# A change to a kernel

A Trainium2 kernel in raw Bass. Each change is traced through the code before it is run; then its result is given, and at the end why.

## The inputs

From the reference program:

~~~python
kernel_name = 'mk_conv_preact_d2_conv_nchw384_r2_940166'
~~~

The reference program's inputs, by name, type and shape:

~~~text
x: float32 [32, 192, 56, 56]
L0_conv_weight: float32 [192, 1, 31, 31]
L0_conv_bias_term: float32 [192]
L1_conv_weight_coord: float32 [1, 4, 2]
L1_conv_radius: float32 [1, 4, 1, 1]
L1_conv_weights: float32 [1, 192, 4]
~~~

## The kernel

This version passes the check below. Parts that the changes do not touch are left out, as marked.

~~~python
from contextlib import ExitStack
import concourse.bass as bass
from concourse import mybir
ALU = mybir.AluOpType
ACT = mybir.ActivationFunctionType
AX_X = mybir.AxisListType.X
F32 = mybir.dt.float32
F32R = mybir.dt.float32r
P = 128
B, C, H, W = 32, 192, 56, 56
GROUPS = 32
CG = C // GROUPS
BANDS = 4
HB = 16
HB_LAST = H - (BANDS - 1) * HB
RUN = HB * W
HALF = RUN // 2
HALVES = H * W // HALF
M = 2 * H
JW = W // 2
N = JW * B
BANK = 512
JH = JW // 2
WP = W + 2
JE = JH + 1
N_X = 2 * JE * B
N_OP = N_X + JE * B
CP = 96
CT = C // CP
K1, K2 = 31, 11
POINTS = 4
EPS = 1e-5
X_RING = 4
H_RING = 3
P_RING = 2
T_RING = 2
AHEAD = 2
FIRST, SECOND = 1, 2
PATTERN = ([(FIRST, 0), (FIRST, 1)] + [x for c in range(CG - 2) for x in ((SECOND, c), (FIRST, c + 2))]
           + [(SECOND, CG - 2), (SECOND, CG - 1)])
SLOTS = len(PATTERN)
FIRST_SLOTS = [s for s in range(SLOTS) if PATTERN[s][0] == FIRST]
SECOND_SLOTS = [s for s in range(SLOTS) if PATTERN[s][0] == SECOND]
NORM_STEPS = 24
class Filter:
    def __init__(self, K, first_pair):
        self.K = K
        self.pad = K // 2
        self.first_pair = first_pair
        self.offset = -1 - 2 * first_pair
        self.d0 = -((self.pad + self.offset + 1) // 2)
        self.D = (self.pad - self.offset + 1) // 2 - self.d0 + 1
        assert self.d0 % 2 == 0 and self.D % 2 == 0
        self.ms = range(self.d0 // 2, self.d0 // 2 + self.D // 2)
# ... lines 55 to 64 left out
        self.padded = self.L * self.period + self.margin * self.cell
    def taps(self, parity_in, parity_out):
        rest = parity_in - parity_out + self.offset + self.pad
        column = rest % 2
        return column, (column - rest) // 2 - self.d0, len(range(column, self.K, 2))
    def products(self):
        even, odd = (0, JE), (JE, JH)
        x0, x1 = (even, odd) if self.first_pair == 0 else (odd, even)
        return [
            (x0[0], 0, x0[1], JH + 1, [(m, 2 * m - self.d0) for m in self.ms]),
            (x1[0], self.first_pair, x1[1], JH, [(m, 2 * m + 1 - self.d0) for m in self.ms]),
            (2 * JE, -1, JE, JH, [(m, self.D + m - self.ms[0]) for m in self.ms]),
        ]
def slots(i):
    if isinstance(i, int) and i == 0:
        return FIRST_SLOTS
    if isinstance(i, int) and i == GROUPS:
        return SECOND_SLOTS
    return list(range(SLOTS))
def job(i, s):
    if isinstance(i, int) and i == 0:
        return FIRST_SLOTS.index(s)
    if isinstance(i, int) and i == GROUPS:
        return SLOTS * i - CG + SECOND_SLOTS.index(s)
    return i * SLOTS + (s - CG)
def channel(i, s):
    conv, c = PATTERN[s]
    return conv, (i if conv == FIRST else i - 1), c
def ring(i, s, size):
    return job(i if isinstance(i, int) else 1, s) % size
def later(i, s, k):
    here = slots(i)
    at = here.index(s) + k
    if at < len(here):
        return i, here[at]
    if isinstance(i, int) and i == GROUPS:
        return None
    return i + 1, slots(i + 1)[at - len(here)]
def earlier(i, s):
    here = slots(i)
    if s != here[0]:
        return i, here[here.index(s) - 1]
    if isinstance(i, int) and i == 0:
        return None
    return i - 1, slots(i - 1)[-1]
MEASURED = {0: [0], 1: [1], 3: [2, 3], 5: [4, 5]}
NORM1_SLOT = FIRST_SLOTS[-1]
def norm2_slot(i):
    if isinstance(i, int) and i in (0, GROUPS):
        return None
    if isinstance(i, int) and i == GROUPS - 1:
        return SLOTS - AHEAD
    return SLOTS - 1
def norm2_ordinal(i):
    return 2 * GROUPS - 1 if isinstance(i, int) and i == GROUPS - 1 else i * 2 + 2
def positive(value):
    return not isinstance(value, int) or value > 0
def conv_norm_kernel(nc, x, weight1, bias, coord, radius, weight2, out):
    f1, f2 = Filter(K1, -1), Filter(K2, 0)
    with ExitStack() as ctx:
        def sb(name, shape, dt=F32):
            return ctx.enter_context(nc.sbuf_tensor(name, shape, dt))
        def sem(name):
            return ctx.enter_context(nc.semaphore(name))
        raw = sb("raw", [P, X_RING, CG * RUN])
        scratch = sb("scratch", [P, HB * WP])
        xt = sb("xt", [P, B + N_X])
        xs = sb("xs", [P, JE * B])
        x_hi = sb("x_hi", [P, H_RING, N_OP], F32R)
        x_lo = sb("x_lo", [P, H_RING, N_OP], F32R)
        p0 = sb("p0", [P, (JH + 1) * B])
        p1 = sb("p1", [P, JH * B])
        yt = sb("yt", [P, N])
        toep1 = sb("toep1", [P, T_RING, f1.block], F32R)
        toep2 = sb("toep2", [P, T_RING, f2.block], F32R)
        bias_all = sb("bias_all", [P, C])
        part1 = sb("part1", [P, 2, CG, 6])
        part2 = sb("part2", [P, 2, CG, 6])
        norm1 = sb("norm1", [P, 2])
        norm2 = sb("norm2", [P, 2])
# ... lines 145 to 147 left out
        small = sb("small", [B, 8])
# ... lines 149 to 157 left out
        acc = ctx.enter_context(nc.psum_tensor("acc", [P, P_RING, 3, BANK], F32))
        padded1 = nc.dram_tensor("padded1", [C, 2, f1.padded], F32)
        padded2 = nc.dram_tensor("padded2", [C, 2, f2.padded], F32)
        x_landed = sem("x_landed")
# ... lines 162 to 165 left out
        bufs_zeroed = sem("bufs_zeroed")
        area_zeroed = sem("area_zeroed")
        acc_zeroed = sem("acc_zeroed")
        last_band_zeroed = sem("last_band_zeroed")
        toep_zeroed = sem("toep_zeroed")
# ... lines 171 to 175 left out
        parts1_ready = sem("parts1_ready")
        parts2_ready = sem("parts2_ready")
        norm_chain = sem("norm_chain")
        var_ready = sem("var_ready")
        std_ready = sem("std_ready")
        xn_ready = sem("xn_ready")
        xt_ready = sem("xt_ready")
        xs_ready = sem("xs_ready")
        hi_ready = sem("hi_ready")
        lo_ready = sem("lo_ready")
        lo_sums_ready = sem("lo_sums_ready")
        conv_done = sem("conv_done")
        p01_done = sem("p01_done")
        p01_copied = sem("p01_copied")
        even_ready = sem("even_ready")
        odd_rest_ready = sem("odd_rest_ready")
        odd_ready = sem("odd_ready")
        y_ready = sem("y_ready")
        residual_added = sem("residual_added")
# ... lines 195 to 215 left out
        STAGES = [[(f1, 0, 0)], [(f1, 1, 0)], [(f2, 0, 0), (f2, 1, 2)]]
        LAID = [2 * sum(len(x) for x in STAGES[:k + 1]) for k in range(len(STAGES))]
        STORED = [2 + x for x in LAID]
        def x0_x1(tile):
            return tile.rearrange("p (j s b) -> p s j b", s=2, b=B)
        def apart(tile):
            return tile[:, 0:N_X].rearrange("p (s j b) -> p s j b", s=2, b=B)
        padded_image = scratch[:].rearrange("p (h w) -> p h w", w=WP)
        image = padded_image[:, :, 1:1 + W]
        def raw_rows(g, c):
            return raw_channel(g, c).rearrange("p (h w) -> p h w", w=W)
        def raw_channel(g, c):
            return raw[:, g % X_RING, c * RUN:(c + 1) * RUN]
# ... lines 229 to 235 left out
        def blocks(tile):
            return tile.rearrange("p h (j e) -> p j h e", e=2)
# ... lines 238 to 299 left out
            def iteration(i):
                first = isinstance(i, int) and i == 0
                for s in slots(i):
                    n = job(i, s)
                    if positive(n):
                        sp.wait_ge(conv_done, n)
                        next_toeplitz(*earlier(i, s))
                    if first:
                        filters_and_first_loads(n)
                    if s == 1 and not (isinstance(i, int) and i < 2):
                        sp.wait_ge(residual_added, job(i, 0))
                        store(i - 2, CG // 2, CG)
                    if s == 4 and not (isinstance(i, int) and i + 2 >= GROUPS):
                        if positive(i - 1):
                            sp.wait_ge(out_stored, (i - 1) * (16 * BANDS * 2))
                        sp.wait_ge(x_landed, (i + 2) * (16 * BANDS))
                        load_x(i + 2)
                    if s == SECOND_SLOTS[CG // 2 - 1] + 2 and not first:
                        sp.wait_ge(residual_added, job(i, s - 2) + 1)
                        store(i - 1, 0, CG // 2)
# ... lines 320 to 332 left out
        def _(pool):
            def zero_last_band(g0, g1):
                missing = raw[B * (BANDS - 1):P, g0:g1].rearrange("p g (c n) -> p (g c) n", n=RUN)[:, :, HALF:RUN]
                nc.gpsimd.memset(missing, 0.0).then_inc(last_band_zeroed, 1)
            nc.gpsimd.memset(area[:, area_size // 2:], 0.0).then_inc(area_zeroed, 1)
            pool.wait_ge(area_zeroed, 1)
            nc.gpsimd.memset(toep1[:].bitcast(F32), 0.0).then_inc(toep_zeroed, 1)
            nc.gpsimd.memset(toep2[:].bitcast(F32), 0.0).then_inc(toep_zeroed, 1)
            pool.wait_ge(toep_zeroed, 2)
            zero_last_band(0, 1)
            pool.wait_ge(last_band_zeroed, 1)
            zero_last_band(1, X_RING)
            pool.wait_ge(last_band_zeroed, 2)
            def combine(i, s):
                n = job(i, s)
                pool.wait_ge(p01_copied, n * 2 + 2)
                if positive(n):
                    pool.wait_ge(y_ready, n)
                nc.gpsimd.tensor_tensor(x0_x1(yt[:])[:, 0], p0[:, 0:JH * B].rearrange("p (j b) -> p j b", b=B),
                                        p1[:].rearrange("p (j b) -> p j b", b=B), ALU.add).then_inc(even_ready, 1)
                pool.wait_ge(even_ready, n + 1)
                nc.gpsimd.tensor_tensor(p1[:], p0[:, B:(JH + 1) * B], p1[:], ALU.add).then_inc(odd_rest_ready, 1)
            def add_pairs(i, s):
                n = job(i, s)
                pool.wait_ge(xt_ready, n + 1)
                if positive(n):
                    pool.wait_ge(lo_sums_ready, n)
                start = B if PATTERN[s][0] == FIRST else 0
                pairs = x0_x1(xt[:, start:start + N_X])
                nc.gpsimd.tensor_tensor(xs[:].rearrange("p (j b) -> p j b", b=B), pairs[:, 0], pairs[:, 1], ALU.add
                                        ).then_inc(xs_ready, 1)
            def low_sums(i, s):
                n = job(i, s)
                h = ring(i, s, H_RING)
                pool.wait_ge(hi_ready, n * 2 + 2)
                nc.gpsimd.tensor_tensor(x_lo[:, h, N_X:N_OP], xs[:], x_hi[:, h, N_X:N_OP].bitcast(F32), ALU.subtract
                                        ).then_inc(lo_sums_ready, 1)
            for s in slots(0)[:AHEAD]:
                add_pairs(0, s)
                low_sums(0, s)
            def iteration(i):
                for s in slots(i):
                    combine(i, s)
                    after = later(i, s, AHEAD)
                    if after:
                        add_pairs(*after)
                        low_sums(*after)
            iteration(0)
            with pool.Fori(1, GROUPS - 1) as i:
                iteration(i)
            iteration(GROUPS - 1)
            iteration(GROUPS)
        @block.scalar
        def _(act):
            def high_part(i, s):
                n = job(i, s)
                act.wait_ge(xt_ready, n + 1)
                if positive(n - (H_RING - 1)):
                    act.wait_ge(conv_done, n - (H_RING - 1))
                h = ring(i, s, H_RING)
                nc.scalar.activation(apart(x_hi[:, h, :]), x0_x1(xt[:, B:B + N_X]), ACT.Copy).then_inc(hi_ready, 1)
                act.wait_ge(xs_ready, n + 1)
                nc.scalar.activation(x_hi[:, h, N_X:N_OP], xs[:], ACT.Copy).then_inc(hi_ready, 1)
            def copy_products(i, s):
                n = job(i, s)
                act.wait_ge(p01_done, n + 1)
                if positive(n):
                    act.wait_ge(odd_ready, n)
                acc_n = acc[:, ring(i, s, P_RING)]
                nc.scalar.activation(p0[:], acc_n[:, 0, 0:(JH + 1) * B], ACT.Copy).then_inc(p01_copied, 1)
                nc.scalar.activation(p1[:], acc_n[:, 1, 0:JH * B], ACT.Copy).then_inc(p01_copied, 1)
            def root(f):
                act.wait_ge(var_ready, f + 1)
                nc.scalar.activation(small[:, 5:6], small[:, 4:5], ACT.Sqrt).then_inc(std_ready, 1)
            def filters_high(k):
                done = LAID[k] - 2 * len(STAGES[k])
                if k > 0:
                    act.wait_ge(padded_stored, 16 * STORED[k - 1])
                else:
                    act.wait_ge(area_zeroed, 1)
                for f, t, place in STAGES[k]:
                    for e in range(2):
                        done += 1
                        act.wait_ge(taps_laid, done)
                        dst = padded_rows(f, place + e, 0).bitcast(F32R)
                        nc.scalar.activation(dst[:, :, :, 0:f.D], work(f, e), ACT.Copy).then_inc(w_hi_ready, 1)
                        nc.scalar.activation(dst[:, :, :, f.D:f.L], work_sums(f), ACT.Copy).then_inc(w_hi_ready, 1)
            filters_high(0)
            root(0)
            for s in slots(0)[:AHEAD]:
                high_part(0, s)
            def iteration(i):
                peeled = isinstance(i, int)
                for s in slots(i):
                    copy_products(i, s)
                    if s == NORM1_SLOT and not (peeled and (i == 0 or i >= GROUPS - 1)):
                        root(i * 2 + 1)
                    if s == norm2_slot(i):
                        root(norm2_ordinal(i))
                    after = later(i, s, AHEAD)
                    if after:
                        high_part(*after)
                    if peeled and i == 0:
                        k = job(i, s)
                        if k == CG - 1 - AHEAD:
                            root(1)
                        if k in (0, 2):
                            filters_high(k // 2 + 1)
                        if k == CG - 1:
                            root(2)
# ... lines 443 to 448 left out
        def _(dve):
            def normalisation(f, g, parts, parts_ready, norm):
                done = [0]
                def link(ins):
                    done[0] += 1
                    ins.then_inc(norm_chain, 1)
                def settle():
                    dve.wait_ge(norm_chain, f * NORM_STEPS + done[0])
                dve.wait_ge(parts_ready, (g + 1) * (2 * CG))
                nc.vector.memset(small[:, 1:2], 0.0)
# ... lines 459 to 490 left out
                for q in range(BANDS):
                    link(nc.vector.tensor_copy(norm[B * q:B * q + B, :], small[:, 6:8]))
                settle()
                assert done[0] == NORM_STEPS
            def statistics(parts, parts_ready, g, c):
                for k in range(2):
                    held = P if k == 0 else B * (BANDS - 1)
                    nc.vector.bn_stats(parts[0:held, k, c, :], raw_channel(g, c)[0:held, k * HALF:(k + 1) * HALF]
                                       ).then_inc(parts_ready, 1)
            def prepare(i, s):
                n = job(i, s)
                conv, g, c = channel(i, s)
                norm = norm1 if conv == FIRST else norm2
                if positive(n):
                    dve.wait_ge(xt_ready, n)
                if positive(n - AHEAD):
                    dve.wait_ge(residual_added, n - AHEAD)
                nc.vector.tensor_scalar(image, raw_rows(g, c), norm[:, 0:1], norm[:, 1:2],
                                        ALU.subtract, ALU.mult).then_inc(xn_ready, 1)
                dve.wait_ge(xn_ready, n + 1)
                if positive(n):
                    dve.wait_ge(lo_ready, n)
                    dve.wait_ge(xs_ready, n)
                nc.vector.transpose(xt[:, B:B + (JW + 1) * B].rearrange("p (j b) -> p j b", b=B),
                                    blocks(padded_image)[:, :, ::-1, :]).then_inc(xt_ready, 1)
            def low_part(i, s):
                n = job(i, s)
                h = ring(i, s, H_RING)
                dve.wait_ge(hi_ready, n * 2 + 1)
                nc.vector.tensor_tensor(apart(x_lo[:, h, :]), x0_x1(xt[:, B:B + N_X]),
                                        apart(x_hi[:, h, :].bitcast(F32)), ALU.subtract).then_inc(lo_ready, 1)
            def bring_back(i, s, prepared):
                n = job(i, s)
                dve.wait_ge(conv_done, n + 1)
                dve.wait_ge(odd_rest_ready, n + 1)
                nc.vector.tensor_tensor(x0_x1(yt[:])[:, 1],
                                        acc[:, ring(i, s, P_RING), 2, 0:JH * B].rearrange("p (j b) -> p j b", b=B),
                                        p1[:].rearrange("p (j b) -> p j b", b=B), ALU.subtract).then_inc(odd_ready, 1)
                dve.wait_ge(odd_ready, n + 1)
                dve.wait_ge(xt_ready, prepared)
                if positive(n):
                    dve.wait_ge(residual_added, n)
                nc.vector.transpose(blocks(image), yt[:].rearrange("p (j b) -> p j b", b=B)).then_inc(y_ready, 1)
            def add_residual(i, s):
                n = job(i, s)
                conv, g, c = channel(i, s)
                dve.wait_ge(y_ready, n + 1)
                if conv == FIRST:
                    nc.vector.scalar_tensor_tensor(raw_rows(g, c), image, bias_all[:, bass.ds(g * CG + c, 1)],
                                                   raw_rows(g, c), ALU.add, ALU.add).then_inc(residual_added, 1)
                else:
                    nc.vector.tensor_tensor(raw_rows(g, c), image, raw_rows(g, c), ALU.add
                                            ).then_inc(residual_added, 1)
            nc.vector.memset(area[:, 0:area_size // 2], 0.0).then_inc(bufs_zeroed, 1)
            nc.vector.memset(spare[:, work_start:work_start + 2 * work_size], 0.0).then_inc(bufs_zeroed, 1)
            nc.vector.memset(xt[:, 0:B], 0.0).then_inc(bufs_zeroed, 1)
            nc.vector.memset(xt[:, N_X:], 0.0).then_inc(bufs_zeroed, 1)
            nc.vector.memset(padded_image[:, :, ::WP - 1], 0.0).then_inc(bufs_zeroed, 1)
            dve.wait_ge(bufs_zeroed, 5)
            steps = [0]
            def step(ins):
                steps[0] += 1
                ins.then_inc(taps_chain, 1)
                dve.wait_ge(taps_chain, steps[0])
            def taps_11x11():
                for k in range(K2):
# ... lines 557 to 605 left out
            filters_low(0)
            nc.vector.memset(acc[B * (BANDS - 1):P], 0.0).then_inc(acc_zeroed, 1)
            dve.wait_ge(x_landed, 16 * BANDS)
            for c in range(CG):
                statistics(part1, parts1_ready, 0, c)
            normalisation(0, 0, part1, parts1_ready, norm1)
            dve.wait_ge(last_band_zeroed, 1)
            for s in slots(0)[:AHEAD]:
                prepare(0, s)
                low_part(0, s)
            taps_11x11()
            def iteration(i):
                peeled = isinstance(i, int)
                for s in slots(i):
                    conv, g, c = channel(i, s)
                    after = later(i, s, AHEAD)
                    measure_next = not (peeled and (i == 0 or i >= GROUPS - 1))
                    if s == 0 and measure_next:
                        dve.wait_ge(x_landed, (i + 2) * (16 * BANDS))
                    if s == norm2_slot(i):
                        normalisation(norm2_ordinal(i), i, part2, parts2_ready, norm2)
                    if after:
                        prepare(*after)
                    if measure_next:
                        for c1 in MEASURED.get(s, []):
                            statistics(part1, parts1_ready, i + 1, c1)
                        if s == NORM1_SLOT:
                            normalisation(i * 2 + 1, i + 1, part1, parts1_ready, norm1)
                    n = job(i, s)
                    bring_back(i, s, min(n + 1 + AHEAD, SLOTS * GROUPS) if isinstance(n, int) else n + (1 + AHEAD))
                    if after:
                        low_part(*after)
                    add_residual(i, s)
                    if conv == FIRST:
                        dve.wait_ge(residual_added, job(i, s) + 1)
                        nc.vector.memset(wait_carrier[:], 0.0)
                        statistics(part2, parts2_ready, i, c)
                    if peeled and n == CG - 1 - AHEAD:
                        dve.wait_ge(last_band_zeroed, 2)
                        dve.wait_ge(x_landed, 16 * BANDS * 2)
                        for c1 in range(CG):
                            statistics(part1, parts1_ready, 1, c1)
                        normalisation(1, 1, part1, parts1_ready, norm1)
                    if peeled and n in (0, 2):
                        filters_low(n // 2 + 1)
                if peeled and i == 0:
                    normalisation(2, 0, part2, parts2_ready, norm2)
# ... lines 653 to 658 left out
        def _(pe):
            pe.wait_ge(acc_zeroed, 1)
            def toeplitz(toep, f, place, part, k):
                return bass.AP(toep, place * f.block + k * f.slab + part, [[T_RING * f.block, P], [2, M]])
            def convolve(i, s, f, toep, place):
                h, p = ring(i, s, H_RING), ring(i, s, P_RING)
                for bank, (start, j_in, n_in, n_out, matrices) in enumerate(f.products()):
                    if bank == 2:
                        pe.wait_ge(lo_sums_ready, job(i, s) + 1)
                    matrices = sorted(matrices, key=lambda x: abs(x[0]))
                    for m, k in matrices:
                        j0, j1 = max(0, j_in - m), min(n_out, j_in + n_in - m)
                        dst = acc[0:M, p, bank, j0 * B:j1 * B]
                        cols = slice((start + j0 + m - j_in) * B, (start + j1 + m - j_in) * B)
                        for part, src in ((0, x_hi), (0, x_lo), (1, x_hi)):
                            last = nc.tensor.matmul(dst, toeplitz(toep, f, place, part, k), src[:, h, cols],
                                                    start=(m == 0 and part == 0 and src is x_hi),
                                                    stop=(m == matrices[-1][0] and part == 1), skip_group_check=True)
                    if bank == 1:
                        last.then_inc(p01_done, 1)
                return last
            def iteration(i):
                for s in slots(i):
                    n = job(i, s)
                    pe.wait_ge(lo_ready, n + 1)
                    if positive(n + 1 - P_RING):
                        pe.wait_ge(odd_ready, n + 1 - P_RING)
                    conv, g, c = channel(i, s)
                    f, toep, landed = (f1, toep1, toep1_landed) if conv == FIRST else (f2, toep2, toep2_landed)
                    pe.wait_ge(landed[c % T_RING], g * (16 * 2 * BANDS * CG // T_RING) + 16 * 2 * BANDS * (c // T_RING + 1))
                    last = convolve(i, s, f, toep, c % T_RING)
                    last.then_inc(conv_done, 1)
            iteration(0)
            with pe.Fori(1, GROUPS - 1) as i:
                iteration(i)
            iteration(GROUPS - 1)
            iteration(GROUPS)
_INS = ["x", "L0_conv_weight", "L0_conv_bias_term", "L1_conv_weight_coord", "L1_conv_radius", "L1_conv_weights"]
def kernel(**inputs):
# ... lines 698 to 702 left out
    for name in _INS:
        a = _np.ascontiguousarray(inputs[name])
        arrays[f"in_{name}_dram"] = a
        args.append(nc.dram_tensor(f"in_{name}_dram", a.shape, mybir.dt.from_np(a.dtype), kind="ExternalInput").ap())
    out = nc.dram_tensor("out_0_dram", (B, C, H, W), F32, kind="ExternalOutput").ap()
# ... lines 708 to 711 left out
~~~

## The check

Each version is built for the chip and then run in the instruction-level simulator with its race detector on. The run must end, and the outputs must be finite and agree with the reference within bounds. A version can fail by a data race, a semaphore race, a deadlock, NaN or inf, wrong values, a read of memory that it has not written, or a refusal by the build. The simulator fills memory that was never written with NaN and refuses most reads of bytes that still belong to an earlier tile. The race detector takes semaphore waits and drains, with what follows from them, as order. Queue order serves between TensorE's matmuls and transposes, except in the row-tile case below; on another engine it does not order a compute instruction's write after an earlier compute instruction's read, whatever the distance. It also counts as data races, when nothing orders them, two engines on one PSUM bank and 32-partition quadrant, reads included; two matmuls from different row tiles of one tiling mode into one bank and quadrant; and two Pool instructions in which different Q7 cores both read or both write the same 16 partitions, the cores being counted from each operand's start partition. A wait on an engine's compute instruction covers its earlier compute instructions. Most reads of SBUF or PSUM bytes last written under another tensor's name are refused, padding included.

## Change 1, to the kernel above

~~~diff
--- before.py
+++ after.py
@@ -23,8 +23,9 @@
 JH = JW // 2
 WP = W + 2
 JE = JH + 1
-N_X = 2 * JE * B
-N_OP = N_X + JE * B
+N_D = JE * B
+N_T = (2 * JE + 1) * B
+N_OP = 3 * N_D
 CP = 96
 CT = C // CP
 K1, K2 = 31, 11
@@ -34,6 +35,7 @@
 H_RING = 3
 P_RING = 2
 T_RING = 2
+I_RING = 2
 AHEAD = 2
 FIRST, SECOND = 1, 2
 PATTERN = ([(FIRST, 0), (FIRST, 1)] + [x for c in range(CG - 2) for x in ((SECOND, c), (FIRST, c + 2))]
@@ -41,7 +43,7 @@
 SLOTS = len(PATTERN)
 FIRST_SLOTS = [s for s in range(SLOTS) if PATTERN[s][0] == FIRST]
 SECOND_SLOTS = [s for s in range(SLOTS) if PATTERN[s][0] == SECOND]
-NORM_STEPS = 24
+NORM_STEPS = 25
 class Filter:
     def __init__(self, K, first_pair):
         self.K = K
@@ -68,12 +70,15 @@
         column = rest % 2
         return column, (column - rest) // 2 - self.d0, len(range(column, self.K, 2))
     def products(self):
-        even, odd = (0, JE), (JE, JH)
-        x0, x1 = (even, odd) if self.first_pair == 0 else (odd, even)
+        if self.first_pair == 0:
+            b, d1, d3 = (-1, JH), (-1, JE), (0, JE)
+        else:
+            b, d1, d3 = (-3, JE), (-3, JE), (-3, JE)
+        taps = range(self.D // 2)
         return [
-            (x0[0], 0, x0[1], JH + 1, [(m, 2 * m - self.d0) for m in self.ms]),
-            (x1[0], self.first_pair, x1[1], JH, [(m, 2 * m + 1 - self.d0) for m in self.ms]),
-            (2 * JE, -1, JE, JH, [(m, self.D + m - self.ms[0]) for m in self.ms]),
+            (0, *b, [(m, self.D + m) for m in taps]),
+            (JE, *d1, [(m, 2 * m) for m in taps]),
+            (2 * JE, *d3, [(m, 2 * m + 1) for m in taps]),
         ]
 def slots(i):
     if isinstance(i, int) and i == 0:
@@ -108,13 +113,17 @@
         return None
     return i - 1, slots(i - 1)[-1]
 MEASURED = {0: [0], 1: [1], 3: [2, 3], 5: [4, 5]}
-NORM1_SLOT = FIRST_SLOTS[-1]
-def norm2_slot(i):
-    if isinstance(i, int) and i in (0, GROUPS):
-        return None
-    if isinstance(i, int) and i == GROUPS - 1:
-        return SLOTS - AHEAD
-    return SLOTS - 1
+NORM1_SLOT = 7
+NORM2_SLOT = 10
+LAST_FIRST = FIRST_SLOTS[-1]
+def early_norm2(i):
+    return isinstance(i, int) and i in (0, GROUPS - 1)
+def late_norm2(i):
+    return not (isinstance(i, int) and i in (0, GROUPS - 1, GROUPS))
+def norm_ordinal(conv, g):
+    if conv == FIRST:
+        return 0 if isinstance(g, int) and g == 0 else g * 2 - 1
+    return norm2_ordinal(g)
 def norm2_ordinal(i):
     return 2 * GROUPS - 1 if isinstance(i, int) and i == GROUPS - 1 else i * 2 + 2
 def positive(value):
@@ -127,13 +136,12 @@
         def sem(name):
             return ctx.enter_context(nc.semaphore(name))
         raw = sb("raw", [P, X_RING, CG * RUN])
-        scratch = sb("scratch", [P, HB * WP])
-        xt = sb("xt", [P, B + N_X])
-        xs = sb("xs", [P, JE * B])
+        images = sb("images", [P, I_RING, HB * WP])
+        xt = sb("xt", [P, N_T])
+        xd = sb("xd", [P, 2 * N_D])
         x_hi = sb("x_hi", [P, H_RING, N_OP], F32R)
         x_lo = sb("x_lo", [P, H_RING, N_OP], F32R)
-        p0 = sb("p0", [P, (JH + 1) * B])
-        p1 = sb("p1", [P, JH * B])
+        p2 = sb("p2", [P, JH * B])
         yt = sb("yt", [P, N])
         toep1 = sb("toep1", [P, T_RING, f1.block], F32R)
         toep2 = sb("toep2", [P, T_RING, f2.block], F32R)
@@ -156,6 +164,7 @@
         hat = sb("hat", [CP, K2 * K2])
         taps2 = sb("taps2", [CP, CT, K2 * K2])
         acc = ctx.enter_context(nc.psum_tensor("acc", [P, P_RING, 3, BANK], F32))
+        y_image = ctx.enter_context(nc.psum_tensor("y_image", [P, 2 * BANK], F32))
         padded1 = nc.dram_tensor("padded1", [C, 2, f1.padded], F32)
         padded2 = nc.dram_tensor("padded2", [C, 2, f2.padded], F32)
         x_landed = sem("x_landed")
@@ -180,17 +189,18 @@
         std_ready = sem("std_ready")
         xn_ready = sem("xn_ready")
         xt_ready = sem("xt_ready")
-        xs_ready = sem("xs_ready")
-        hi_ready = sem("hi_ready")
-        lo_ready = sem("lo_ready")
-        lo_sums_ready = sem("lo_sums_ready")
+        xd_ready = sem("xd_ready")
+        hi_b_ready = sem("hi_b_ready")
+        hi_d_ready = sem("hi_d_ready")
+        lo_b_ready = sem("lo_b_ready")
+        lo_d_ready = sem("lo_d_ready")
+        p2_done = sem("p2_done")
+        p1_done = sem("p1_done")
         conv_done = sem("conv_done")
-        p01_done = sem("p01_done")
-        p01_copied = sem("p01_copied")
+        p2_copied = sem("p2_copied")
         even_ready = sem("even_ready")
-        odd_rest_ready = sem("odd_rest_ready")
         odd_ready = sem("odd_ready")
-        y_ready = sem("y_ready")
+        image_ready = sem("image_ready")
         residual_added = sem("residual_added")
         out_stored = sem("out_stored")
         x_dram = x.rearrange("b (g c) h w -> b g c (h w)", c=CG)
@@ -218,10 +228,18 @@
         STORED = [2 + x for x in LAID]
         def x0_x1(tile):
             return tile.rearrange("p (j s b) -> p s j b", s=2, b=B)
-        def apart(tile):
-            return tile[:, 0:N_X].rearrange("p (s j b) -> p s j b", s=2, b=B)
-        padded_image = scratch[:].rearrange("p (h w) -> p h w", w=WP)
-        image = padded_image[:, :, 1:1 + W]
+        def pairs(tile):
+            return tile.rearrange("p (j b) -> p j b", b=B)
+        def image(k):
+            return images[:, k, :].rearrange("p (h w) -> p h w", w=WP)
+        def even_pairs(first, count):
+            return xt[:, 2 * first * B:(2 * first + 2 * count - 1) * B].rearrange(
+                "p (j b) -> p j b", b=B)[:, ::2]
+        def odd_pairs(first, count):
+            return xt[:, (2 * first + 1) * B:(2 * first + 2 * count) * B].rearrange(
+                "p (j b) -> p j b", b=B)[:, ::2]
+        def middle(s):
+            return (odd_pairs(0, JE), JE) if PATTERN[s][0] == FIRST else (even_pairs(1, JH), JH)
         def raw_rows(g, c):
             return raw_channel(g, c).rearrange("p (h w) -> p h w", w=W)
         def raw_channel(g, c):
@@ -343,40 +361,25 @@
             pool.wait_ge(last_band_zeroed, 1)
             zero_last_band(1, X_RING)
             pool.wait_ge(last_band_zeroed, 2)
-            def combine(i, s):
-                n = job(i, s)
-                pool.wait_ge(p01_copied, n * 2 + 2)
-                if positive(n):
-                    pool.wait_ge(y_ready, n)
-                nc.gpsimd.tensor_tensor(x0_x1(yt[:])[:, 0], p0[:, 0:JH * B].rearrange("p (j b) -> p j b", b=B),
-                                        p1[:].rearrange("p (j b) -> p j b", b=B), ALU.add).then_inc(even_ready, 1)
-                pool.wait_ge(even_ready, n + 1)
-                nc.gpsimd.tensor_tensor(p1[:], p0[:, B:(JH + 1) * B], p1[:], ALU.add).then_inc(odd_rest_ready, 1)
-            def add_pairs(i, s):
+            def differences(i, s):
                 n = job(i, s)
                 pool.wait_ge(xt_ready, n + 1)
                 if positive(n):
-                    pool.wait_ge(lo_sums_ready, n)
-                start = B if PATTERN[s][0] == FIRST else 0
-                pairs = x0_x1(xt[:, start:start + N_X])
-                nc.gpsimd.tensor_tensor(xs[:].rearrange("p (j b) -> p j b", b=B), pairs[:, 0], pairs[:, 1], ALU.add
-                                        ).then_inc(xs_ready, 1)
-            def low_sums(i, s):
-                n = job(i, s)
-                h = ring(i, s, H_RING)
-                pool.wait_ge(hi_ready, n * 2 + 2)
-                nc.gpsimd.tensor_tensor(x_lo[:, h, N_X:N_OP], xs[:], x_hi[:, h, N_X:N_OP].bitcast(F32), ALU.subtract
-                                        ).then_inc(lo_sums_ready, 1)
+                    pool.wait_ge(lo_d_ready, n)
+                d1, d3 = pairs(xd[:, 0:N_D]), pairs(xd[:, N_D:2 * N_D])
+                if PATTERN[s][0] == FIRST:
+                    nc.gpsimd.tensor_tensor(d1, even_pairs(0, JE), odd_pairs(0, JE), ALU.subtract).then_inc(xd_ready, 1)
+                    nc.gpsimd.tensor_tensor(d3, even_pairs(1, JE), odd_pairs(0, JE), ALU.subtract).then_inc(xd_ready, 1)
+                else:
+                    nc.gpsimd.tensor_tensor(d1, odd_pairs(0, JE), even_pairs(1, JE), ALU.subtract).then_inc(xd_ready, 1)
+                    nc.gpsimd.tensor_tensor(d3, odd_pairs(0, JE), even_pairs(0, JE), ALU.subtract).then_inc(xd_ready, 1)
             for s in slots(0)[:AHEAD]:
-                add_pairs(0, s)
-                low_sums(0, s)
+                differences(0, s)
             def iteration(i):
                 for s in slots(i):
-                    combine(i, s)
                     after = later(i, s, AHEAD)
                     if after:
-                        add_pairs(*after)
-                        low_sums(*after)
+                        differences(*after)
             iteration(0)
             with pool.Fori(1, GROUPS - 1) as i:
                 iteration(i)
@@ -384,23 +387,34 @@
             iteration(GROUPS)
         @block.scalar
         def _(act):
-            def high_part(i, s):
+            def normalise(i, s):
+                n = job(i, s)
+                conv, g, c = channel(i, s)
+                norm = norm1 if conv == FIRST else norm2
+                if c == 0:
+                    act.wait_ge(norm_chain, (norm_ordinal(conv, g) + 1) * NORM_STEPS)
+                if positive(n - 1):
+                    act.wait_ge(xt_ready, n - 1)
+                nc.scalar.activation(image(ring(i, s, I_RING))[:, :, 1:1 + W], raw_rows(g, c), ACT.Identity,
+                                     bias=norm[:, 0:1], scale=norm[:, 1:2]).then_inc(xn_ready, 1)
+            def high_b(i, s):
                 n = job(i, s)
                 act.wait_ge(xt_ready, n + 1)
                 if positive(n - (H_RING - 1)):
                     act.wait_ge(conv_done, n - (H_RING - 1))
-                h = ring(i, s, H_RING)
-                nc.scalar.activation(apart(x_hi[:, h, :]), x0_x1(xt[:, B:B + N_X]), ACT.Copy).then_inc(hi_ready, 1)
-                act.wait_ge(xs_ready, n + 1)
-                nc.scalar.activation(x_hi[:, h, N_X:N_OP], xs[:], ACT.Copy).then_inc(hi_ready, 1)
-            def copy_products(i, s):
-                n = job(i, s)
-                act.wait_ge(p01_done, n + 1)
+                source, held = middle(s)
+                nc.scalar.activation(pairs(x_hi[:, ring(i, s, H_RING), 0:held * B]), source, ACT.Copy
+                                     ).then_inc(hi_b_ready, 1)
+            def high_d(i, s):
+                n = job(i, s)
+                act.wait_ge(xd_ready, n * 2 + 2)
+                nc.scalar.activation(x_hi[:, ring(i, s, H_RING), N_D:N_OP], xd[:], ACT.Copy).then_inc(hi_d_ready, 1)
+            def copy_p2(i, s):
+                n = job(i, s)
+                act.wait_ge(p2_done, n + 1)
                 if positive(n):
                     act.wait_ge(odd_ready, n)
-                acc_n = acc[:, ring(i, s, P_RING)]
-                nc.scalar.activation(p0[:], acc_n[:, 0, 0:(JH + 1) * B], ACT.Copy).then_inc(p01_copied, 1)
-                nc.scalar.activation(p1[:], acc_n[:, 1, 0:JH * B], ACT.Copy).then_inc(p01_copied, 1)
+                nc.scalar.activation(p2[:], acc[:, ring(i, s, P_RING), 0, 0:JH * B], ACT.Copy).then_inc(p2_copied, 1)
             def root(f):
                 act.wait_ge(var_ready, f + 1)
                 nc.scalar.activation(small[:, 5:6], small[:, 4:5], ACT.Sqrt).then_inc(std_ready, 1)
@@ -420,26 +434,31 @@
             filters_high(0)
             root(0)
             for s in slots(0)[:AHEAD]:
-                high_part(0, s)
+                normalise(0, s)
+                high_b(0, s)
+                high_d(0, s)
+            normalise(*later(0, 0, AHEAD))
             def iteration(i):
                 peeled = isinstance(i, int)
                 for s in slots(i):
-                    copy_products(i, s)
+                    after, then = later(i, s, AHEAD), later(i, s, AHEAD + 1)
+                    if after:
+                        high_b(*after)
                     if s == NORM1_SLOT and not (peeled and (i == 0 or i >= GROUPS - 1)):
                         root(i * 2 + 1)
-                    if s == norm2_slot(i):
+                    if s == NORM2_SLOT and late_norm2(i):
                         root(norm2_ordinal(i))
-                    after = later(i, s, AHEAD)
+                    copy_p2(i, s)
                     if after:
-                        high_part(*after)
-                    if peeled and i == 0:
-                        k = job(i, s)
-                        if k == CG - 1 - AHEAD:
-                            root(1)
-                        if k in (0, 2):
-                            filters_high(k // 2 + 1)
-                        if k == CG - 1:
-                            root(2)
+                        high_d(*after)
+                    if peeled and i == 0 and job(i, s) == CG - 1 - AHEAD:
+                        root(1)
+                    if s == LAST_FIRST and early_norm2(i):
+                        root(norm2_ordinal(i))
+                    if then:
+                        normalise(*then)
+                    if peeled and i == 0 and job(i, s) in (0, 2):
+                        filters_high(job(i, s) // 2 + 1)
             iteration(0)
             with act.Fori(1, GROUPS - 1) as i:
                 iteration(i)
@@ -447,13 +466,15 @@
             iteration(GROUPS)
         @block.vector
         def _(dve):
-            def normalisation(f, g, parts, parts_ready, norm):
+            def normalisation(f, g, parts, parts_ready, norm, normalised=None):
                 done = [0]
                 def link(ins):
                     done[0] += 1
                     ins.then_inc(norm_chain, 1)
                 def settle():
                     dve.wait_ge(norm_chain, f * NORM_STEPS + done[0])
+                if normalised is not None:
+                    dve.wait_ge(xn_ready, normalised)
                 dve.wait_ge(parts_ready, (g + 1) * (2 * CG))
                 nc.vector.memset(small[:, 1:2], 0.0)
                 link(nc.vector.bn_aggr(agg[:, 0, :], parts[:, 0].rearrange("p c k -> p (c k)")))
@@ -487,6 +508,8 @@
                 link(nc.vector.tensor_scalar(small[:, 0:1], small[:, 3:4], -0.5, 1.5, ALU.mult, ALU.add))
                 settle()
                 link(nc.vector.tensor_tensor(small[:, 7:8], small[:, 7:8], small[:, 0:1], ALU.mult))
+                settle()
+                link(nc.vector.scalar_tensor_tensor(small[:, 6:7], small[:, 6:7], -1.0, small[:, 7:8], ALU.mult, ALU.mult))
                 settle()
                 for q in range(BANDS):
                     link(nc.vector.tensor_copy(norm[B * q:B * q + B, :], small[:, 6:8]))
@@ -497,56 +520,72 @@
                     held = P if k == 0 else B * (BANDS - 1)
                     nc.vector.bn_stats(parts[0:held, k, c, :], raw_channel(g, c)[0:held, k * HALF:(k + 1) * HALF]
                                        ).then_inc(parts_ready, 1)
-            def prepare(i, s):
-                n = job(i, s)
-                conv, g, c = channel(i, s)
-                norm = norm1 if conv == FIRST else norm2
-                if positive(n):
-                    dve.wait_ge(xt_ready, n)
-                if positive(n - AHEAD):
-                    dve.wait_ge(residual_added, n - AHEAD)
-                nc.vector.tensor_scalar(image, raw_rows(g, c), norm[:, 0:1], norm[:, 1:2],
-                                        ALU.subtract, ALU.mult).then_inc(xn_ready, 1)
+            def transpose_in(i, s):
+                n = job(i, s)
                 dve.wait_ge(xn_ready, n + 1)
                 if positive(n):
-                    dve.wait_ge(lo_ready, n)
-                    dve.wait_ge(xs_ready, n)
-                nc.vector.transpose(xt[:, B:B + (JW + 1) * B].rearrange("p (j b) -> p j b", b=B),
-                                    blocks(padded_image)[:, :, ::-1, :]).then_inc(xt_ready, 1)
-            def low_part(i, s):
+                    dve.wait_ge(lo_b_ready, n)
+                    dve.wait_ge(xd_ready, n * 2)
+                nc.vector.transpose(pairs(xt[:, B:B + (JW + 1) * B]),
+                                    blocks(image(ring(i, s, I_RING)))[:, :, ::-1, :]).then_inc(xt_ready, 1)
+            def low_b(i, s):
                 n = job(i, s)
                 h = ring(i, s, H_RING)
-                dve.wait_ge(hi_ready, n * 2 + 1)
-                nc.vector.tensor_tensor(apart(x_lo[:, h, :]), x0_x1(xt[:, B:B + N_X]),
-                                        apart(x_hi[:, h, :].bitcast(F32)), ALU.subtract).then_inc(lo_ready, 1)
-            def bring_back(i, s, prepared):
-                n = job(i, s)
-                dve.wait_ge(conv_done, n + 1)
-                dve.wait_ge(odd_rest_ready, n + 1)
-                nc.vector.tensor_tensor(x0_x1(yt[:])[:, 1],
-                                        acc[:, ring(i, s, P_RING), 2, 0:JH * B].rearrange("p (j b) -> p j b", b=B),
-                                        p1[:].rearrange("p (j b) -> p j b", b=B), ALU.subtract).then_inc(odd_ready, 1)
+                source, held = middle(s)
+                dve.wait_ge(hi_b_ready, n + 1)
+                nc.vector.tensor_tensor(pairs(x_lo[:, h, 0:held * B]), source,
+                                        pairs(x_hi[:, h, 0:held * B].bitcast(F32)), ALU.subtract).then_inc(lo_b_ready, 1)
+            def low_d(i, s):
+                n = job(i, s)
+                h = ring(i, s, H_RING)
+                dve.wait_ge(hi_d_ready, n + 1)
+                nc.vector.tensor_tensor(x_lo[:, h, N_D:N_OP], xd[:], x_hi[:, h, N_D:N_OP].bitcast(F32), ALU.subtract
+                                        ).then_inc(lo_d_ready, 1)
+            def outer(i, s, parity, bank, ready):
+                conv, g, c = channel(i, s)
+                y = pairs(yt[:])[:, parity::2]
+                product = pairs(acc[:, ring(i, s, P_RING), bank, 0:JH * B])
+                if conv == FIRST:
+                    nc.vector.scalar_tensor_tensor(y, product, bias_all[:, bass.ds(g * CG + c, 1)], pairs(p2[:]),
+                                                   ALU.add, ALU.add).then_inc(ready, 1)
+                else:
+                    nc.vector.tensor_tensor(y, product, pairs(p2[:]), ALU.add).then_inc(ready, 1)
+            def even_outputs(i, s):
+                n = job(i, s)
+                dve.wait_ge(p1_done, n + 1)
+                dve.wait_ge(p2_copied, n + 1)
+                if positive(n):
+                    dve.wait_ge(image_ready, n)
+                outer(i, s, 0, 1, even_ready)
+            def odd_outputs(i, s):
+                dve.wait_ge(conv_done, job(i, s) + 1)
+                outer(i, s, 1, 2, odd_ready)
+            def transpose_out(i, s):
+                n = job(i, s)
+                dve.wait_ge(even_ready, n + 1)
                 dve.wait_ge(odd_ready, n + 1)
-                dve.wait_ge(xt_ready, prepared)
                 if positive(n):
                     dve.wait_ge(residual_added, n)
-                nc.vector.transpose(blocks(image), yt[:].rearrange("p (j b) -> p j b", b=B)).then_inc(y_ready, 1)
+                nc.vector.transpose(pairs(y_image[:, 0:N]), pairs(yt[:])).then_inc(image_ready, 1)
             def add_residual(i, s):
                 n = job(i, s)
                 conv, g, c = channel(i, s)
-                dve.wait_ge(y_ready, n + 1)
-                if conv == FIRST:
-                    nc.vector.scalar_tensor_tensor(raw_rows(g, c), image, bias_all[:, bass.ds(g * CG + c, 1)],
-                                                   raw_rows(g, c), ALU.add, ALU.add).then_inc(residual_added, 1)
-                else:
-                    nc.vector.tensor_tensor(raw_rows(g, c), image, raw_rows(g, c), ALU.add
-                                            ).then_inc(residual_added, 1)
+                dve.wait_ge(image_ready, n + 1)
+                rows = raw_rows(g, c).rearrange("p h (j e) -> p h j e", e=2)
+                nc.vector.tensor_tensor(rows, y_image[:, 0:N].rearrange("p (j h e) -> p h j e", h=HB, e=2), rows, ALU.add
+                                        ).then_inc(residual_added, 1)
+            def statistics2(i, s):
+                dve.wait_ge(residual_added, job(i, s) + 1)
+                nc.vector.memset(wait_carrier[:], 0.0)
+                conv, g, c = channel(i, s)
+                statistics(part2, parts2_ready, g, c)
             nc.vector.memset(area[:, 0:area_size // 2], 0.0).then_inc(bufs_zeroed, 1)
             nc.vector.memset(spare[:, work_start:work_start + 2 * work_size], 0.0).then_inc(bufs_zeroed, 1)
             nc.vector.memset(xt[:, 0:B], 0.0).then_inc(bufs_zeroed, 1)
-            nc.vector.memset(xt[:, N_X:], 0.0).then_inc(bufs_zeroed, 1)
-            nc.vector.memset(padded_image[:, :, ::WP - 1], 0.0).then_inc(bufs_zeroed, 1)
-            dve.wait_ge(bufs_zeroed, 5)
+            nc.vector.memset(xt[:, N_T - B:], 0.0).then_inc(bufs_zeroed, 1)
+            for k in range(I_RING):
+                nc.vector.memset(image(k)[:, :, ::WP - 1], 0.0).then_inc(bufs_zeroed, 1)
+            dve.wait_ge(bufs_zeroed, 4 + I_RING)
             steps = [0]
             def step(ins):
                 steps[0] += 1
@@ -611,45 +650,50 @@
             normalisation(0, 0, part1, parts1_ready, norm1)
             dve.wait_ge(last_band_zeroed, 1)
             for s in slots(0)[:AHEAD]:
-                prepare(0, s)
-                low_part(0, s)
+                transpose_in(0, s)
+                low_b(0, s)
+                low_d(0, s)
             taps_11x11()
             def iteration(i):
                 peeled = isinstance(i, int)
                 for s in slots(i):
                     conv, g, c = channel(i, s)
-                    after = later(i, s, AHEAD)
+                    n = job(i, s)
+                    after, before = later(i, s, AHEAD), earlier(i, s)
                     measure_next = not (peeled and (i == 0 or i >= GROUPS - 1))
-                    if s == 0 and measure_next:
-                        dve.wait_ge(x_landed, (i + 2) * (16 * BANDS))
-                    if s == norm2_slot(i):
-                        normalisation(norm2_ordinal(i), i, part2, parts2_ready, norm2)
                     if after:
-                        prepare(*after)
+                        transpose_in(*after)
+                    if before and PATTERN[before[1]][0] == FIRST and not (early_norm2(before[0]) and before[1] == LAST_FIRST):
+                        statistics2(*before)
                     if measure_next:
+                        if s == 0:
+                            dve.wait_ge(x_landed, (i + 2) * (16 * BANDS))
                         for c1 in MEASURED.get(s, []):
                             statistics(part1, parts1_ready, i + 1, c1)
                         if s == NORM1_SLOT:
-                            normalisation(i * 2 + 1, i + 1, part1, parts1_ready, norm1)
-                    n = job(i, s)
-                    bring_back(i, s, min(n + 1 + AHEAD, SLOTS * GROUPS) if isinstance(n, int) else n + (1 + AHEAD))
+                            normalisation(i * 2 + 1, i + 1, part1, parts1_ready, norm1, job(i, LAST_FIRST) + 1)
+                    if s == NORM2_SLOT and late_norm2(i):
+                        normalisation(norm2_ordinal(i), i, part2, parts2_ready, norm2, job(i, SLOTS - 1) + 1)
+                    even_outputs(i, s)
                     if after:
-                        low_part(*after)
+                        low_b(*after)
+                    odd_outputs(i, s)
+                    transpose_out(i, s)
+                    if after:
+                        low_d(*after)
                     add_residual(i, s)
-                    if conv == FIRST:
-                        dve.wait_ge(residual_added, job(i, s) + 1)
-                        nc.vector.memset(wait_carrier[:], 0.0)
-                        statistics(part2, parts2_ready, i, c)
-                    if peeled and n == CG - 1 - AHEAD:
+                    if peeled and i == 0 and n == CG - 1 - AHEAD:
                         dve.wait_ge(last_band_zeroed, 2)
                         dve.wait_ge(x_landed, 16 * BANDS * 2)
                         for c1 in range(CG):
                             statistics(part1, parts1_ready, 1, c1)
-                        normalisation(1, 1, part1, parts1_ready, norm1)
-                    if peeled and n in (0, 2):
+                        normalisation(1, 1, part1, parts1_ready, norm1, job(0, LAST_FIRST) + 1)
+                    if s == LAST_FIRST and early_norm2(i):
+                        statistics2(i, s)
+                        normalisation(norm2_ordinal(i), i, part2, parts2_ready, norm2,
+                                      None if i == 0 else job(i, SLOTS - 1) + 1)
+                    if peeled and i == 0 and n in (0, 2):
                         filters_low(n // 2 + 1)
-                if peeled and i == 0:
-                    normalisation(2, 0, part2, parts2_ready, norm2)
             iteration(0)
             with dve.Fori(1, GROUPS - 1) as i:
                 iteration(i)
@@ -661,33 +705,33 @@
             def toeplitz(toep, f, place, part, k):
                 return bass.AP(toep, place * f.block + k * f.slab + part, [[T_RING * f.block, P], [2, M]])
             def convolve(i, s, f, toep, place):
-                h, p = ring(i, s, H_RING), ring(i, s, P_RING)
-                for bank, (start, j_in, n_in, n_out, matrices) in enumerate(f.products()):
-                    if bank == 2:
-                        pe.wait_ge(lo_sums_ready, job(i, s) + 1)
-                    matrices = sorted(matrices, key=lambda x: abs(x[0]))
+                n, h, p = job(i, s), ring(i, s, H_RING), ring(i, s, P_RING)
+                done = (p2_done, p1_done, conv_done)
+                for bank, (start, shift, held, matrices) in enumerate(f.products()):
+                    if bank == 1:
+                        pe.wait_ge(lo_d_ready, n + 1)
+                    def outputs(m):
+                        return max(0, -(m + shift)), min(JH, held - (m + shift))
+                    matrices = sorted(matrices, key=lambda x: outputs(x[0])[0] - outputs(x[0])[1])
                     for m, k in matrices:
-                        j0, j1 = max(0, j_in - m), min(n_out, j_in + n_in - m)
+                        j0, j1 = outputs(m)
                         dst = acc[0:M, p, bank, j0 * B:j1 * B]
-                        cols = slice((start + j0 + m - j_in) * B, (start + j1 + m - j_in) * B)
+                        cols = slice((start + j0 + m + shift) * B, (start + j1 + m + shift) * B)
                         for part, src in ((0, x_hi), (0, x_lo), (1, x_hi)):
                             last = nc.tensor.matmul(dst, toeplitz(toep, f, place, part, k), src[:, h, cols],
-                                                    start=(m == 0 and part == 0 and src is x_hi),
+                                                    start=(m == matrices[0][0] and part == 0 and src is x_hi),
                                                     stop=(m == matrices[-1][0] and part == 1), skip_group_check=True)
-                    if bank == 1:
-                        last.then_inc(p01_done, 1)
-                return last
+                    last.then_inc(done[bank], 1)
             def iteration(i):
                 for s in slots(i):
                     n = job(i, s)
-                    pe.wait_ge(lo_ready, n + 1)
+                    pe.wait_ge(lo_b_ready, n + 1)
                     if positive(n + 1 - P_RING):
                         pe.wait_ge(odd_ready, n + 1 - P_RING)
                     conv, g, c = channel(i, s)
                     f, toep, landed = (f1, toep1, toep1_landed) if conv == FIRST else (f2, toep2, toep2_landed)
                     pe.wait_ge(landed[c % T_RING], g * (16 * 2 * BANDS * CG // T_RING) + 16 * 2 * BANDS * (c // T_RING + 1))
-                    last = convolve(i, s, f, toep, c % T_RING)
-                    last.then_inc(conv_done, 1)
+                    convolve(i, s, f, toep, c % T_RING)
             iteration(0)
             with pe.Fori(1, GROUPS - 1) as i:
                 iteration(i)
~~~

### Trace

1. The diff, in order.
- Constants: `N_D` = 15*32 = 480, `N_T` = 31*32 = 992, `N_OP` = 1440, `I_RING` = 2, `NORM_STEPS` 25.
- `products()`: bank 0 holds the shared product, banks 1 and 2 the difference products.
- `NORM1_SLOT` = 7, `NORM2_SLOT` = 10, and ordinal helpers.
- Buffers: `scratch` becomes `images`, `xs` becomes `xd`, `p0`/`p1` become `p2`; PSUM gains `y_image`. Semaphores are renamed.
- Pool: `combine` goes; `differences` replaces the sums.
- ACT: gains `normalise`, reading `raw` and `norm`; `high_b`, `high_d`, `copy_p2`.
- DVE: loses the normalising `tensor_scalar`; gains `low_b`, `low_d`, `outer`, `transpose_out` into PSUM, and a 25th chain step.
- PE: one increment per bank.

2. Algebra for FIRST: pad 15, offset 1, so d0 = -8, D = 16, old m from -4 to 3, new m' = m+4. Old even output: A·x[2(j+m)+1] + B·x[2(j+m)+2]. New index k = j+m'-3 = j+m+1. `odd_pairs(0, JE)` is column 2k, so the shared operand is x[2(j+m)+2]. d1 is column 2k-1 minus 2k, and A·d1 + (A+B)·b gives the old sum. d3 is column 2k+1 minus 2k, giving the odd output.

3. SECOND: d0 = -2, D = 6, m from -1 to 1, shift -1. b is column 2k+1, d1 is 2k minus it, and d3 with shift 0 is column 2k+2 minus 2k+1. All three match the old formula. The last block read is 30, zeroed by `xt[:, N_T - B:]`. The first matrix in each bank after the sort covers all 14 outputs (FIRST m'=3, range 0 to 14), so `start` falls on a full-width write.

4. PSUM: `acc` takes 2*3 = 6 banks and `y_image` 2, total 8. Could two engines meet in one bank? ACT reads bank 0 after `p2_done`, DVE bank 1 after `p1_done`, and bank 2 after `conv_done`, while PE proceeds to the next bank. PE reuses ring place p at job n after `odd_ready` >= n-1, which covers job n-2's odd output and, through DVE order and `p2_copied`, its other reads. `y_image` is touched by DVE only, in fp32, with one PSUM input per instruction. No meeting is found.

5. SBUF growth: `images` +3712 bytes, `xd` +1920, `p2` -1920 against the old pair, `xt` unchanged. Growth is small; no total can be formed.

6. Reuse waits. `differences(n)` waits `lo_d_ready` >= n, and `low_d` itself waited on `hi_d_ready`, so `xd` is free. `transpose_in(n)` waits `lo_b_ready` n and `xd_ready` 2n, so `xt` is free. `high_b(n)` waits `conv_done` n-2, freeing the ring of three, and `low_b` inherits this through `hi_b_ready`. `yt` is freed by `image_ready` n, `y_image` by `residual_added` n, `p2` by `odd_ready` n. `normalise(n)` waits `xt_ready` n-1, so image place n mod 2 has been transposed. These hold.

7. Deadlock? Iteration 0 has slots 0,1,3,5,7,9 as jobs 0..5. ACT step 2 normalises job 5, so `normalisation(1, ..., job(0, LAST_FIRST) + 1)` at step 3 finds `xn_ready` 6. ACT then does `root(1)`, and `normalise` of job 6 waits `norm_chain` 2*25 = 50. At step 5 `root(2)` precedes job 8's wait for 75. Middle iteration: DVE normalises at slots 7 and 10; ACT asks for the results at slots 9 and 11. At i = 31 norm2 is ordinal 63 after slot 9, wanting slot 11 normalised, which ACT did at slot 8. No cycle appears.

8. The moved read of `raw`. `normalise` reads `raw_rows(g, c)`: all 128 partitions, all 896 columns. Band 3 lacks columns 448 to 895 on partitions 96 to 127. Who writes those? Pool, in `zero_last_band(0, 1)`: `nc.gpsimd.memset(missing, 0.0).then_inc(last_band_zeroed, 1)`. In the old kernel the reader was DVE's `tensor_scalar`, after `dve.wait_ge(last_band_zeroed, 1)`. That wait still stands on DVE, after `normalisation(0, 0, ...)` and before `transpose_in(0, s)`, but DVE no longer makes that read.

9. Does ACT reach the order another way? Before `normalise(0, 0)` the printed ACT waits are `area_zeroed` 1, `taps_laid`, `var_ready` 1 and `norm_chain` 25. `area_zeroed` is Pool's first memset, before the band memset, so it says nothing of later ones. `norm_chain` 25 is complete at the end of `normalisation(0, 0, ...)`, before DVE executes the `last_band_zeroed` wait. The statistics skip the missing half (`held` is 96 for k = 1), so they neither touch it nor need its wait. Engines keep separate instruction streams and synchronise only through semaphores, as the Trainium skill's architecture page states, so Pool's early issue gives no order.

10. Could hidden lines supply it? `filters_low`, `filters_and_first_loads` and part of `normalisation` are partly unseen; loads write bytes disjoint from the missing half, and no printed line makes `x_landed` follow the memset. Hidden lines are not guessed at. For job 1 the order exists: ACT has waited `xd_ready` 2 in `high_d(0, 0)`, and Pool issues `differences` only after `pool.wait_ge(last_band_zeroed, 2)`. Groups 1 to 3 are covered likewise. Only job 0, channel 0 of group 0, is open: ACT's first read of partitions 96 to 127, columns 448 to 895, against Pool's memset.

11. Other moved reads: for SECOND, `raw` is written by `add_residual`, then `statistics2`, then `normalisation`, whose `norm_chain` total ACT awaits at c = 0, covering all six channels. `norm1` and `norm2` are rewritten only after `xn_ready` counts of their last reader. Closed.

12. Weighing: arithmetic, banks and counts agree. The one fault is the unordered pair memset/`normalise(0, 0)`. It does not depend on the schedule for a detector that counts semaphore order; if ACT ran early the same bytes would be unwritten, but Pool's work is short beside filter building, so the race is met first. Forecast: a data race on `raw`.

Verdict before the run: it fails with a data race (chance of passing: 14 in 100).

### Result

The version failed with a data race.

~~~text
RaceCondition: Single-core race (core 0)
READ(raw) without proper synchronization with prior op WRITE(raw) which is Pool instruction #8, but this READ is only synchronized with Pool instructions through #5.
Prior Instruction I-1186 :  PL Memset wait:S[toep_zeroed]>=2 out=[dt.float32@raw_set+2064832:[[21504, 32], [896, 6], [1, 448]]] mode=Const constant=0  update:S[last_band_zeroed]++1
Current Instruction I-1384 : ACT Activation wait:S[norm_chain]>=25 out=[dt.float32@images_set+1:[[1856, 128], [58, 16], [1, 56]]] in=[dt.float32@raw_set:[[21504, 128], [1, 896]], dt.float32@norm1_set:[[2, 128], [1, 1]], dt.float32@norm1_set+1:[[2, 128], [1, 1]], 0] func=ActivationFunctionType.Identity  update:S[xn_ready]++1
~~~

## Trying a fix

Step 9 found it: Pool instruction #8 is the 32-partition, 448-column memset of `zero_last_band(0, 1)`; ACT, at `norm_chain` 25, is synchronised only through Pool #5. ACT needs its own `last_band_zeroed` 1 wait before `normalise(0, 0)`; step 10 already orders the later groups.

~~~diff
--- before.py
+++ after.py
@@ -434,4 +434,5 @@
             filters_high(0)
             root(0)
+            act.wait_ge(last_band_zeroed, 1)
             for s in slots(0)[:AHEAD]:
                 normalise(0, s)
~~~

The wait stands on ACT before `normalise(0, 0)`, so the memset of group 0 precedes it. Pool reaches that memset without needing ACT, on the printed waits, so no cycle arises. The second increment of `last_band_zeroed` comes after Pool's own wait for 1, hence no semaphore race. No count or buffer changes. The remaining risk is a later fault that this early stop hid, in PSUM transposes or left-out lines. Chance of passing: 83 in 100.

The patched version passed the check.

The run confirms that one ACT wait on `last_band_zeroed` clears the race and that no fault behind it shows in the simulator; the patched version was not run on a chip. It cures the fault and keeps the whole change, giving up only ACT's freedom to start `normalise(0, 0)` before Pool's memset ends. Moving DVE's `last_band_zeroed` wait ahead of `normalisation(0, 0, ...)` would carry the order through `norm_chain`, untested; so a wait of ACT's own is one way to give the order, not the only one, as "ACT needs its own" suggests.

## Why change 1 failed

The check's rule decides the case: a read on one engine needs order, by semaphore waits or drains and what follows from them, after another engine's write of the same bytes. Before the change, DVE's own `last_band_zeroed` wait stood ahead of its `tensor_scalar`.

The Trainium skill's architecture page says that engines run independently and that unsynchronised access to the same memory is a real hazard, so a chip is exposed too. Whether Pool would in fact be late there is not run.

The trace in hindsight. Steps 8 and 9 decided it and hold: the read moved to ACT, the wait stayed on DVE, and `norm_chain` 25 completes before that wait.

Step 10 left hidden lines open. The message settles that they give no order for this pair. The pass bears out that groups 1 to 3 were ordered already, since the added wait counts only the first memset. It does not test that claim for channels 1 to 5 of group 0, which the same wait covers; for them the argument of step 10 stands on the printed waits.

Step 12's remark that Pool's work is short beside filter building was a guess at timing; that the order is missing follows from the semaphores without it. The algebra, ring and deadlock findings of steps 2 to 7 fit the pass of the patched version, in the simulator only.

To carry over. When a read or a write moves to another engine, list every wait on the old engine that ordered it, including those for one-time memsets of padding, and check that the new engine still has each order: by a wait of its own on that semaphore, as in the patch, or by a wait on something that is itself ordered after the awaited access.
